# A change to a kernel

A Trainium2 kernel in raw Bass. Each change is traced through the code before it is run; then its result is given, and at the end why.

## The inputs

From the reference program:

~~~python
kernel_name = 'mk_conv_attn_hybrid_d4_conv_nchw384_r4_3f19fc'
~~~

The reference program's inputs, by name, type and shape:

~~~text
x: float32 [16, 96, 16, 16]
L0_conv_qkv_w: float32 [288, 96]
L0_conv_proj_w: float32 [96, 96]
L0_conv_proj_b: float32 [96]
L1_conv_Wq: float32 [96, 96]
L1_conv_Wk: float32 [96, 96]
L1_conv_Wv: float32 [96, 96]
L1_conv_head_w: float32 [6, 6]
L1_conv_gamma: float32 [6]
L1_conv_beta: float32 [6]
L1_conv_projW: float32 [96, 96]
L1_conv_projb: float32 [96]
L2_attn_w_attn: float32 [96, 288]
L2_attn_w_proj: float32 [96, 96]
L2_ffn_W1: float32 [384, 96]
L2_ffn_b1: float32 [384]
L2_ffn_W2: float32 [96, 384]
L2_ffn_b2: float32 [96]
L3_attn_qkv_w: float32 [288, 96]
L3_attn_qkv_b: float32 [288]
L3_attn_out_w: float32 [96, 96]
L3_attn_out_b: float32 [96]
L3_ffn_gate_w: float32 [96, 4]
L3_ffn_gate_b: float32 [4]
L3_ffn_w1: float32 [4, 96, 384]
L3_ffn_b1: float32 [4, 384]
L3_ffn_w2: float32 [4, 384, 96]
L3_ffn_b2: float32 [4, 96]
~~~

## The kernel

This version passes the check below. Parts that the changes do not touch are left out, as marked.

~~~python
import numpy as np
from contextlib import ExitStack
import concourse.bass as bass
from concourse import mybir
F32 = mybir.dt.float32
BF16 = mybir.dt.bfloat16
F32R = mybir.dt.float32r
ALU = mybir.AluOpType
ACT = mybir.ActivationFunctionType
AX = mybir.AxisListType
B, C, HH, WW = 16, 96, 16, 16
N = HH * WW
P = 128
NT = B * N // P
TPI = N // P
SB = 8
M = (HH // SB) * (WW // SB)
H0 = 8
NH, HD = 6, 16
QS = HD ** -0.5
HID = 4 * C
NJ = HID // P
NG = 5
GI = B // NG
GT = GI * N
NE = 4
QB = 128.0
QEPS = 1e-5
STK = 16 * 6
START = 1
NEG = -1e30
ONE = C
W96 = [("l0_q", C), ("l0_k", C), ("l0_v", C), ("l0_p", C), ("l0_pb", 1),
       ("l1_q", C), ("l1_k", C), ("l1_v", C), ("l1_hw", NH), ("l1_p", C),
# ... lines 35 to 41 left out
def columns(parts):
    at, where = 0, {}
    for name, n in parts:
        where[name] = (at, at + n)
        at += n
    return where, at
NORM = {"gn0": 1, "gn1": 2, "ln2": 3, "lnf2": 4, "ln3": 5, "lnf3": 6}
TURN = {"ln2": 0, "lnf2": 8, "ln3": 16, "lnf3": 24}
LOOP_ADDS = {"xb": B + 2, "q_ps": B + 2, "hi": B + 2, "lo": B + 2, "stacked": STK * (B + 2), "v_ps": B + 1, "v_sb": B + 1,
# ... lines 51 to 54 left out
def hybrid_kernel(nc, x_d, w96_d, w128_d, out_d):
    ctx = ExitStack()
    with ctx:
        def sb(name, shape, dt=F32):
            return ctx.enter_context(nc.sbuf_tensor(name, shape, dt))
        sems = {}
        def sg(name):
            if name not in sems:
                sems[name] = ctx.enter_context(nc.semaphore(name))
            return sems[name]
        def own(l, what):
            return sg(f"l1_{what}" if l == 1 else f"causal_{what}")
        def upto(l, what, count):
            return own(l, what), count + (LOOP_ADDS[what] if l == 3 else 0)
        mix_d = nc.dram_tensor("l1_mix", [B, NH, N, HD], F32, kind="Internal").ap()
# ... lines 70 to 72 left out
        xn = sb("xn", [P, (B + 2) * N])
        tok_all = sb("tok", [P, TPI + NT, C])
        tok = tok_all[:, TPI:, :]
        on_all = sb("on", [P, TPI + NT, C])
        on = on_all[:, TPI:, :]
        big = sb("big", [P, NJ * NG * GT])
# ... lines 79 to 89 left out
        qk = sb("qk", [P, 2, NH, 2, N], F32R)
        vh = sb("vh", [P, 2, TPI, NH, 2 * HD])
        nmax = sb("nmax", [P, 2, 2, TPI])
        rsum = sb("rsum", [P, 2, 2, TPI])
        rrec = sb("rrec", [P, 2, 2, TPI])
        ee = sb("ee", [P, 2, 2, TPI, N])
        ots = sb("ots", [P, 2, N])
        junk = sb("junk", [P, N])
        sqj = sb("sqj", [P, 2, TPI * N])
        ssq = sb("ssq", [P, 2, NH])
        ssqa = sb("ssqa", [P, B, NH])
        h3 = sb("h3", [P, 4, 512])
        ysc = sb("ysc", [P, NE, C])
        ps = ctx.enter_context(nc.psum_tensor("ps", [P, 8, 512], F32))
        def wa(name, rows=P):
            a, b = C96[name]
            return w96[0:rows, a:b]
        def wb(name, rows=P):
            a, b = C128[name]
            return w128[0:rows, a:b]
        ident = wb("ident")
        def last_dim(ap, n):
            return ap.unsqueeze(ap.ndim).broadcast_to(list(ap.shape) + [n])
        def mid_dim(ap, at, n):
            shape = list(ap.shape)
            return ap.unsqueeze(at).broadcast_to(shape[:at] + [n] + shape[at:])
# ... lines 116 to 130 left out
        qh = big[:, 7168:7168 + 2 * NH * N].rearrange("p (a h t) -> p a h t", a=2, h=NH)
        y1 = big[:, :].rearrange("p (j t) -> p j t", j=NJ)
        y2 = on
        amax = sb("amax", [P, 4, NG])
        gate = sb("gate", [P, 2, NT, NE])
        cmp = sb("cmp", [P, 6, NT])
        gsel = sb("gsel", [P, NE, NT])
        block = ctx.enter_context(nc.Block())
        def scores_cols(l, qc):
            return N if l == 1 else P * (qc + 1)
        def blocks(l):
            return [(q, t) for t in range(TPI) for q in range(TPI) if l == 1 or t <= q]
        @block.sync
        def _(sp):
            half = B * N // 4
            for i in range(4):
                sp.dma_start(xc[:, i * half:(i + 1) * half], x_d[:, i * half:(i + 1) * half]).then_inc(sg(f"x_loaded{i}"), 16)
            sp.dma_start(w128[:, :], w128_d).then_inc(sg("w128_loaded"), 16)
            sp.dma_start(w96[:, :], w96_d).then_inc(sg("w96_loaded"), 16)
            on_v = on[:, :, :].rearrange("p (i q) (g d) -> p i q g d", q=TPI, d=HD)
            for i in range(B):
                sp.wait_ge(sg("l1_out"), i // 4 + 1)
                for q in range(TPI):
                    sp.dma_start(mix_d[i, :, q * P:(q + 1) * P, :].rearrange("g q d -> q g d"),
                                 on_v[:, i, q]).then_inc(sg(f"l1_stored{i // 4}"), 16)
            flat = mix_d.rearrange("i g q d -> (i g q d)").rearrange("(t p c) -> p t c", p=P, c=C)
            for r in range(4):
                sp.wait_ge(sg(f"l1_stored{r}"), 16 * TPI * 4)
                sp.dma_start(tok[:, r * 8:(r + 1) * 8, :], flat[:, r * 8:(r + 1) * 8, :]).then_inc(sg(f"l1_mixed{r}"), 16)
            for l in (2, 3):
                def stack(n, par):
                    for part, moves in ((hi, ((0, 0, 2), (1, 0, 1), (2, 1, 2))), (lo, ((3, 0, 2), (2, 0, 1), (1, 1, 2)))):
                        sp.wait_ge(*upto(l, "hi" if part is hi else "lo", n + 1))
                        for t, a0, a1 in moves:
                            sp.dma_start(qk[t * HD:(t + 1) * HD, par, :, a0:a1, :].bitcast(F32),
                                         part[:, a0:a1, :].bitcast(F32)).then_inc(own(l, "stacked"), 16)
                stack(0, 0)
                stack(1, 1)
                with sp.Fori(0, B // 2) as it:
                    for par in range(2):
                        stack(it * 2 + (par + 2), par)
                sp.wait_ge(*upto(l, "stacked", STK * (B + 2)))
            with sp.Fori(0, NT // 4) as t:
                sp.wait_ge(sg("moe_block"), t + 1)
                sp.dma_start(out_d[:, bass.ds(t * 4, 4), :], tok[:, bass.ds(t * 4, 4), :]).then_inc(sg("stored"), 16)
            sp.wait_ge(sg("stored"), 16 * (NT // 4))
        @block.gpsimd
        def _(pool):
            nc.gpsimd.memset(ones[:, :], 1.0).then_inc(sg("ones_set"), 1)
            nc.gpsimd.memset(l0_bd, 0.0).then_inc(sg("bd_zeroed"), 1)
            nc.gpsimd.memset(xn[:, B * N:], 0.0).then_inc(sg("pad_zeroed"), 1)
            pool.wait_ge(sg("pad_zeroed"), 1)
            pool.sem_inc(sg("zeroed"), START)
            for n, t in enumerate((qh[C:P], xn[C:P, 0:B * N], xb[C:P], kh[C:P], ots[:, :, :], vh[:, :, :, :, :], qk[:, :, :, :, :].bitcast(F32),
                      tok_all[:, 0:TPI, :], on_all[:, 0:TPI, :])):
                pool.wait_ge(sg("zeroed"), START + n)
                nc.gpsimd.memset(t, 0.0).then_inc(sg("zeroed"), 1)
            pool.wait_ge(sg("zeroed"), START + 9)
            for n, t in enumerate((xn[ONE:ONE + 1, :], xb[ONE:ONE + 1, :, :], ots[ONE:ONE + 1, :, :])):
                nc.gpsimd.memset(t, 1.0).then_inc(sg("ones_rows"), 1)
                pool.wait_ge(sg("ones_rows"), n + 1)
            pool.wait_ge(sg("w128_loaded"), 16)
            nc.gpsimd.tensor_copy(identb[:, :], ident).then_inc(sg("bf_consts"), 1)
            nc.gpsimd.tensor_copy(maskb[:, :], wb("mask")).then_inc(sg("bf_consts"), 1)
            pool.wait_ge(sg("pad_zeroed"), 1)
            def stage(l, n, par):
                pool.wait_ge(sg("pad_zeroed"), 1)
                nc.gpsimd.tensor_copy(xb[0:C, par, :], xn[0:C, bass.ds(n * N, N)]).then_inc(own(l, "xb"), 1)
            def mix(l, n, par):
                pool.wait_ge(sg("l1_q_sb"), n + 1)
                for g in range(NH):
                    last = nc.gpsimd.tensor_tensor(qh[0:C, par, g, :], qs[:, :], wa("l1_hw", C)[:, g:g + 1].broadcast_to([C, N]), ALU.mult)
                last.then_inc(sg("l1_qmix"), 1)
            for l in (1, 2, 3):
                pool.wait_ge(sg(f"l{l}_xn"), 1)
                pool.wait_ge(sg("w96_loaded"), 16)
                for n in range(2):
                    stage(l, n, n)
                if l == 1:
                    for n in range(2):
                        mix(l, n, n)
                with pool.Fori(0, B // 2) as it:
                    for par in range(2):
                        i = it * 2 + par
                        pool.wait_ge(*upto(l, "v_ps", i + 1))
                        stage(l, i + 2, par)
                        if l == 1:
                            pool.wait_ge(sg("l1_s_ps"), i * 3 + 3)
                            mix(l, i + 2, par)
                if l == 2:
                    for k in range(2):
                        pool.wait_ge(sg(f"f2_amax{k}"), 1)
                        nc.gpsimd.partition_all_reduce(amax[:, 2 * k + 1, :], amax[:, 2 * k, :], P,
                                                       bass.bass_isa.ReduceOp.max).then_inc(sg(f"f2_gmax{k}"), 1)
        @block.scalar
        def _(act):
            for name in ["l1_et0", "l1_et1", "causal_et1", "moe_h"]:
                act.sem_inc(sg(name), START)
            def norm_sqrt(name, rows, cols):
                act.wait_ge(sg("norm_ve"), NORM[name])
                nc.scalar.activation(st[0:rows, 3, 0:cols], st[0:rows, 2, 0:cols], ACT.Sqrt).then_inc(sg("norm_sd"), 1)
# ... lines 232 to 236 left out
            act.wait_ge(sg("l0_logit"), 1)
            nc.scalar.activation(aff[:, :, :], a0[:, :, :], ACT.Exp, scale=C ** -0.5).then_inc(sg("l0_exp"), 1)
            nc.scalar.activation(st[:, 5, :], st[:, 4, :], ACT.Exp, scale=-C ** -0.5).then_inc(sg("l0_exp"), 1)
            act.wait_ge(sg("l0_qkv_ps"), 1)
            nc.scalar.activation(qkv0[:, :, :], ps[0:C, 2, 0:3 * B * M].rearrange("p (a b) -> p a b", a=3), ACT.Copy).then_inc(sg("l0_qkv"), 1)
            act.wait_ge(sg("l0_sc"), 1)
            nc.scalar.activation(pr2[:, :, :, :], pr[:, :, :, :], ACT.Exp, scale=(C // H0) ** -0.5).then_inc(sg("l0_sexp"), 1)
            act.wait_ge(sg("l0_proj_ps"), 1)
            nc.scalar.activation(s64[:, 5, :], ps[0:C, 0, 0:B * M], ACT.Identity, bias=wa("l0_pb", C)).then_inc(sg("l0_stf2"), 1)
            act.wait_ge(sg("l0_stft_ps"), 1)
            nc.scalar.activation(stft[:, :], ps[0:B * M, 1, 0:C], ACT.Copy).then_inc(sg("l0_stft"), 1)
            for g in range(8):
                act.wait_ge(sg("l0_at_ps"), g + 1)
                nc.scalar.activation(l0_at[:, g * 512:(g + 1) * 512], ps[0:B * M, 4 + g % 2, :], ACT.Copy).then_inc(sg("l0_at"), 1)
            def copy_probs(l, k, h, hh):
                w = len(blocks(l)) * P
                act.wait_ge(*upto(l, "tr", START + 2 * k + hh + 1))
                nc.scalar.activation(et[:, h, 0:w], ps[:, 4 + hh, 0:w], ACT.Copy).then_inc(own(l, f"et{hh}"), 1)
            def exps(l, k, kp):
                act.wait_ge(*upto(l, "max", k + 1))
                if not isinstance(k, int):
                    act.wait_ge(*upto(l, "tr", START + 2 * k - 2))
                    if l == 1:
                        act.wait_ge(sg("l1_ssq"), START + k - 1)
                for hh in range(2):
                    for qc in range(TPI):
                        w = scores_cols(l, qc)
                        src = ps[:, 2 * kp + hh, qc * N:qc * N + w]
                        last = nc.scalar.activation(ee[:, kp, hh, qc, 0:w], src, ACT.Exp, bias=nmax[:, kp, hh, qc:qc + 1],
                                                    accum_out=rsum[:, kp, hh, qc:qc + 1])
                    last.then_inc(own(l, "exp"), 1)
            def queries(l, n, par):
                act.wait_ge(*upto(l, "q_ps", n + 1))
                if l == 1:
                    if not isinstance(n, int) or n > 0:
                        act.wait_ge(sg("l1_qmix"), n)
                    nc.scalar.activation(qs[:, :], ps[0:C, 7, 0:N], ACT.Copy, scale=QS).then_inc(sg("l1_q_sb"), 1)
                    nc.scalar.activation(kh[0:C, par, :], ps[0:C, 7, N:2 * N], ACT.Copy).then_inc(sg("l1_k_sb"), 1)
                else:
                    if not isinstance(n, int) or n > 0 or l == 3:
                        act.wait_ge(*upto(l, "stacked", n * STK))
                    nc.scalar.activation(hi[:, :, :], ps[0:C, 7, :].rearrange("p (a t) -> p a t", a=2), ACT.Copy).then_inc(own(l, "hi"), 1)
            def outputs_to_sbuf(l, i):
                act.wait_ge(*upto(l, "av", i + 2))
                nc.scalar.activation(ots[0:C, :, :], ps[0:C, 6, :].rearrange("p (a t) -> p a t", a=2), ACT.Copy).then_inc(own(l, "ot"), 1)
            for l in (1, 2, 3):
                if l == 1:
                    norm_sqrt("gn1", C, B)
                else:
                    norm_sqrt(f"ln{l}", P, NT)
                    for g in range(8):
                        act.wait_ge(sg("ln_t_ps"), TURN[f"ln{l}"] + g + 1)
                        nc.scalar.activation(xn[0:C, g * 512:(g + 1) * 512], ps[0:C, 4 + g % 4, :], ACT.Copy).then_inc(sg("xn_copied"), 1)
                    act.wait_ge(sg("xn_copied"), TURN[f"ln{l}"] + 8)
                    act.sem_inc(sg(f"l{l}_xn"), 1)
                queries(l, 0, 0)
                queries(l, 1, 1)
                exps(l, 0, 0)
                with act.Fori(0, B // 2) as it:
                    for j in range(6):
                        k, u, i, par = it * 6 + j, j % 3, it * 2 + j // 3, j // 3
                        exps(l, k + 1, (j + 1) % 2)
                        if u == 0:
                            outputs_to_sbuf(l, i - 1)
                        if l == 1:
                            copy_probs(l, k, 2 * u, 0)
                        copy_probs(l, k, 2 * u + 1, 1)
                        if u == 1:
                            queries(l, i + 2, par)
                outputs_to_sbuf(l, B - 1)
                if l == 1:
                    act.wait_ge(sg("l1_var"), 1)
                    nc.scalar.activation(st[:, 0:3, :], st[:, 3:6, :], ACT.Sqrt).then_inc(sg("l1_sd"), 1)
                    for g in range(8):
                        act.wait_ge(sg("l1_mt_ps"), g + 1)
                        nc.scalar.activation(xn[0:C, g * 512:(g + 1) * 512], ps[0:C, 4 + g % 2, :], ACT.Copy).then_inc(sg("l1_mt"), 1)
                if l == 2:
                    act.wait_ge(sg("f2_z"), 1)
                    for g in range(NG):
                        n = HID // NG
                        nc.scalar.activation(wa("f2_w1", C)[:, g * n:(g + 1) * n], wa("f2_w1", C)[:, g * n:(g + 1) * n], ACT.Sign,
                                             bias=s64[:, 1, g:g + 1]).then_inc(sg("f2_w1s"), 1)
                    for g in range(NG):
                        n = C // NG
                        v = wb("f2_w2").rearrange("p (j o) -> p j o", j=NJ)[:, :, g * n:(g + 1) * n]
                        nc.scalar.activation(v, v, ACT.Sign, bias=amax[:, 3, g:g + 1]).then_inc(sg("f2_w2s"), 1)
                    norm_sqrt("lnf2", P, NT)
                    for g in range(8):
                        act.wait_ge(sg("ln_t_ps"), TURN["lnf2"] + g + 1)
                        nc.scalar.activation(xn[0:C, g * 512:(g + 1) * 512], ps[0:C, 4 + g % 4, :], ACT.Copy).then_inc(sg("xn_copied"), 1)
                    act.sem_inc(sg("f2_y1"), 6)
                    with act.Fori(0, NG) as g:
                        for b in range(2):
                            for j in range(NJ):
                                act.wait_ge(sg("f2_y1_ps"), g * 6 + (b * NJ + j + 1))
                                nc.scalar.activation(y1[:, j, bass.ds(g * GT + b * (GT // 2), GT // 2)], ps[:, b * NJ + j, 0:GT // 2],
                                                     ACT.Copy).then_inc(sg("f2_y1"), 1)
# ... lines 334 to 337 left out
            for g in range(8):
                act.wait_ge(sg("ln_t_ps"), TURN["lnf3"] + g + 1)
                nc.scalar.activation(xn[0:C, g * 512:(g + 1) * 512], ps[0:C, 4 + g % 4, :], ACT.Copy).then_inc(sg("xn_copied"), 1)
            act.wait_ge(sg("f3_gl"), 1)
            nc.scalar.activation(gate[:, 1, :, :], gate[:, 0, :, :], ACT.Exp).then_inc(sg("f3_gexp"), 1)
            with act.Fori(0, NT // 4) as t:
                for s in range(NE * NJ):
                    act.wait_ge(sg("moe_h_ps"), t * (NE * NJ) + (s + 1))
                    nc.scalar.activation(h3[:, s % 4, :], ps[:, 4 + s % 4, :], ACT.Gelu).then_inc(sg("moe_h"), 1)
        @block.tensor
        def _(pe):
            for name in ["l1_tr", "causal_tr"]:
                pe.sem_inc(sg(name), START)
            mm = nc.tensor.matmul
            def group_sums(name):
                pe.wait_ge(sg("gn_mv"), NORM[name])
                mm(ps[0:C, 0, 0:B], wb("avg3", C), chmv[0:C, 0:B, 0], start=True, stop=True).then_inc(sg("gn_mg"), 1)
                pe.wait_ge(sg("gn_e"), NORM[name])
                mm(ps[0:C, 0, B:2 * B], wb("avg3", C), st[0:C, 1, 0:B], start=True, stop=True).then_inc(sg("gn_vg"), 1)
            def normed_to_channels(name):
                for g in range(8):
                    pe.wait_ge(sg("ln_tn"), TURN[name] + g + 1)
                    if g >= 4:
                        pe.wait_ge(sg("xn_copied"), TURN[name] + g - 3)
                    for t in range(4):
                        last = nc.tensor.transpose(ps[0:C, 4 + g % 4, t * P:(t + 1) * P], on[:, g * 4 + t, :], ident)
                    last.then_inc(sg("ln_t_ps"), 1)
            def tiles_to_channels(src, ready, done, freed, nbank):
                for g in range(8):
                    if ready is not None:
                        ready(g)
                    if g >= nbank:
                        pe.wait_ge(freed, g - nbank + 1)
                    for t in range(4):
                        last = nc.tensor.transpose(ps[0:C, 4 + g % nbank, t * P:(t + 1) * P], src[:, g * 4 + t, :], ident)
                    last.then_inc(done, 1)
# ... lines 374 to 381 left out
                    last = nc.tensor.transpose(ps[:, 4 + g % 2, t * C:(t + 1) * C], xn[0:C, a:a + P], wb("ident", C)[:, 0:C])
# ... lines 383 to 407 left out
            nc.tensor.transpose(ps[0:B * M, 1, 0:C], s64[:, 5, :], wb("ident", C)[:, 0:C]).then_inc(sg("l0_stft_ps"), 1)
# ... lines 409 to 438 left out
            def project_qk(l, n, par):
                pe.wait_ge(*upto(l, "xb", n + 1))
                if not isinstance(n, int) or n > 0:
                    pe.wait_ge(*upto(l, "v_sb", n))
                mm(ps[0:C, 7, 0:N], wa(f"l{l}_q"), xb[:, par, :], start=True, stop=True)
                mm(ps[0:C, 7, N:2 * N], wa(f"l{l}_k"), xb[:, par, :], start=True, stop=True).then_inc(own(l, "q_ps"), 1)
            def parts_ready(l, n):
                for what in ("q_sb", "k_sb") if l == 1 else ("hi", "lo"):
                    if l == 1:
                        pe.wait_ge(sg(f"l1_{what}"), n + 1)
                    else:
                        pe.wait_ge(*upto(l, what, n + 1))
            def project_v(l, n, par):
                for t in range(TPI):
                    last = mm(ps[:, 7, t * C:(t + 1) * C], xb[:, par, t * P:(t + 1) * P], wa(f"l{l}_v"), start=True, stop=True)
                last.then_inc(own(l, "v_ps"), 1)
# ... lines 455 to 460 left out
                            last = nc.tensor.transpose(ps[:, 6, a:a + C], ots[0:C, g, q * P:(q + 1) * P], wb("ident", C)[:, 0:C])
# ... lines 462 to 467 left out
            def keys_ready(l, n):
                if l == 1:
                    pe.wait_ge(sg("l1_qmix"), n + 1)
                    pe.wait_ge(sg("l1_k_sb"), n + 1)
                else:
                    pe.wait_ge(*upto(l, "stacked", (n + 1) * STK))
            for l in (1, 2, 3):
# ... lines 475 to 481 left out
                if l > 1:
                    pe.wait_ge(sg(f"l{l}_xn"), 1)
                    pe.wait_ge(sg(f"l{l}_wq"), 1)
                mm(ps[0:C, 6, :], ident[:, 0:C], xn[:, B * N:(B + 2) * N], start=True, stop=True).then_inc(own(l, "av"), 1)
                project_qk(l, 0, 0)
                parts_ready(l, 0)
# ... lines 488 to 492 left out
                with pe.Fori(0, B // 2) as it:
                    for j in range(6):
# ... lines 495 to 499 left out
                        for hh in range(2):
                            pe.wait_ge(*upto(l, "norm", 2 * k + (hh + 1)))
                            pe.wait_ge(*upto(l, f"et{hh}", START + k))
                            for b, (qc, tc) in enumerate(blocks(l)):
                                last = nc.tensor.transpose(ps[:, 4 + hh, b * P:(b + 1) * P], ee[:, j % 2, hh, qc, tc * P:(tc + 1) * P], ident)
                            last.then_inc(own(l, "tr"), 1)
                        if u == 0:
                            parts_ready(l, i + 1)
# ... lines 508 to 511 left out
                        if u == 2:
                            pe.wait_ge(*upto(l, "added", i + 1))
                            pe.wait_ge(*upto(l, "v_sb", i + 1))
                            for hh in range(2):
                                pe.wait_ge(*upto(l, f"et{hh}", START + k + 1))
                            for g in range(2):
                                for tc in range(TPI):
# ... lines 519 to 523 left out
                outputs(l, B - 1)
                pe.wait_ge(*upto(l, "max", 3 * B + 2))
                pe.wait_ge(*upto(l, "exp", 6 * B + 2))
                pe.wait_ge(*upto(l, "v_sb", B + 1))
# ... lines 528 to 550 left out
                if l == 2:
# ... lines 552 to 558 left out
                    with pe.Fori(0, NG) as g:
                        for b in range(2):
                            for j in range(NJ):
                                pe.wait_ge(sg("f2_y1"), g * 6 + (b * NJ + j + 1))
                                mm(ps[:, b * NJ + j, 0:GT // 2], wa("f2_w1")[:, j * P:(j + 1) * P],
                                   xn[:, bass.ds(g * GT + b * (GT // 2), GT // 2)], start=True, stop=True).then_inc(sg("f2_y1_ps"), 1)
                    pe.wait_ge(sg("f2_w2s"), NG)
                    pe.wait_ge(sg("f2_w2z"), 1)
# ... lines 567 to 581 left out
            last.then_inc(sg("f3_gl_ps"), 1)
            pe.wait_ge(sg("f3_gl"), 1)
            NS = NE * NJ
            def hidden(t, s):
                if s >= 4:
                    pe.wait_ge(sg("moe_h"), START + t * NS + (s - 3))
                mm(ps[:, 4 + s % 4, :], wa("f3_w1")[:, s * P:(s + 1) * P], xn[:, bass.ds(t * 512, 512)],
                   start=True, stop=True).then_inc(sg("moe_h_ps"), 1)
            with pe.Fori(0, NT // 4) as t:
                for s in range(NS + 2):
                    if s < NS:
                        if s < 4:
                            pe.wait_ge(sg("moe_h"), START + t * NS)
                        hidden(t, s)
                    if s >= 2:
                        r = s - 2
                        e, j = r // NJ, r % NJ
                        pe.wait_ge(sg("moe_h"), START + t * NS + (r + 1))
                        for q in range(4):
                            if r == 0:
                                pe.wait_ge(sg("moe_y"), START + t * 4)
                            last = mm(ps[:, q, e * C:(e + 1) * C], h3[:, r % 4, q * P:(q + 1) * P],
                                      wb("f3_w2")[:, r * C:(r + 1) * C], start=(j == 0), stop=(j == NJ - 1))
                last.then_inc(sg("moe_y_ps"), 1)
        @block.vector
        def _(dve):
            for name in ["l1_ssq", "causal_et0", "moe_y"]:
                dve.sem_inc(sg(name), START)
            V = nc.vector
            chain = [0]
            def link(ins):
                chain[0] += 1
                ins.then_inc(sg("dve_chain"), 1)
                dve.wait_ge(sg("dve_chain"), chain[0])
# ... lines 616 to 698 left out
            def maxima(l, k, kp):
                dve.wait_ge(*upto(l, "s_ps", k + 1))
                if l == 1:
                    src = ps[:, 2 * kp:2 * kp + 2, :].rearrange("p h (q t) -> p (h q) t", q=TPI)
                    last = V.tensor_reduce(out=nmax[:, kp, :, :].rearrange("p h q -> p (h q)"), in_=src, axis=AX.X, op=ALU.max, negate=True)
                else:
                    for qc in range(TPI):
                        last = V.tensor_reduce(out=nmax[:, kp, :, qc], in_=ps[:, 2 * kp:2 * kp + 2, qc * N:qc * N + scores_cols(l, qc)],
                                               axis=AX.X, op=ALU.max, negate=True)
                last.then_inc(own(l, "max"), 1)
            def keys(l, n):
                if l > 1:
                    dve.wait_ge(*upto(l, "hi", n + 1))
                    if not isinstance(n, int) or n > 0 or l == 3:
                        dve.wait_ge(*upto(l, "stacked", n * STK))
                    V.tensor_tensor(lo[:, :, :], ps[0:C, 7, :].rearrange("p (a t) -> p a t", a=2), hi[:, :, :].bitcast(F32), ALU.subtract).then_inc(own(l, "lo"), 1)
            def values(l, n, par):
                dve.wait_ge(*upto(l, "v_ps", n + 1))
                if not isinstance(n, int):
                    dve.wait_ge(*upto(l, "ot", n))
                src = ps[:, 7, 0:TPI * C].rearrange("p (t h d) -> p t h d", t=TPI, d=HD)
                V.tensor_copy(vh[:, par, :, :, 0:HD], src).then_inc(own(l, "v_sb"), 1)
            def add_outputs(l, i):
                dve.wait_ge(*upto(l, "out_ps", i + 2))
                if l == 1:
                    for q in range(TPI):
                        src = ps[:, 6, q * 2 * C:(q + 1) * 2 * C].rearrange("p (h d) -> p h d", d=2 * HD)[:, :, 0:HD]
                        dst = on_all[:, TPI + i * TPI + q, :] if isinstance(i, int) else on_all[:, bass.ds(i * TPI + (TPI + q), 1), :].rearrange("p a c -> p (a c)")
                        last = V.tensor_copy(dst.rearrange("p (h d) -> p h d", d=HD), src)
                else:
                    tv = tok_all[:, bass.ds(i * TPI + TPI, TPI), :]
                    last = V.tensor_tensor(tv, ps[:, 6, 0:TPI * C].rearrange("p (t c) -> p t c", c=C), tv, ALU.add)
                last.then_inc(own(l, "added"), 1)
            def normalise(l, k, kp):
                dve.wait_ge(*upto(l, "exp", 2 * k + 2))
                V.reciprocal(rrec[:, kp, :, :], rsum[:, kp, :, :]).then_inc(own(l, "rec"), 1)
                dve.wait_ge(*upto(l, "rec", k + 1))
                for hh in range(2):
                    for qc in range(TPI):
                        v = ee[:, kp, hh, qc, 0:scores_cols(l, qc)]
                        last = V.tensor_scalar(v, v, rrec[:, kp, hh, qc:qc + 1], None, ALU.mult)
                    last.then_inc(own(l, "norm"), 1)
            for l in (1, 2, 3):
                if l == 1:
# ... lines 743 to 746 left out
                    link(V.tensor_scalar(st[0:C, 7, 0:B], st[0:C, 7, 0:B], float(N), None, ALU.mult))
                    V.tensor_copy(xsr, last_dim(st[0:C, 7, 0:B], P)).then_inc(sg("l1_xsum"), 1)
                else:
                    layer_norm(f"ln{l}")
                if l > 1:
                    V.tensor_scalar(wa(f"l{l}_q"), wa(f"l{l}_q"), QS, None, ALU.mult).then_inc(sg(f"l{l}_wq"), 1)
                keys(l, 0)
                values(l, 0, 0)
                keys(l, 1)
                maxima(l, 0, 0)
                maxima(l, 1, 1)
                normalise(l, 0, 0)
                with dve.Fori(0, B // 2) as it:
                    for j in range(6):
                        k, u, par = it * 6 + j, j % 3, j // 3
                        i, npar = it * 2 + par, 1 - par
                        maxima(l, k + 2, j % 2)
                        if l > 1:
                            w = len(blocks(l)) * P
                            dve.wait_ge(*upto(l, "tr", START + 2 * k + 1))
                            V.tensor_copy(et[:, 2 * u, 0:w], ps[:, 4, 0:w]).then_inc(own(l, "et0"), 1)
                        else:
                            dve.wait_ge(sg("l1_norm"), 2 * k + 2)
                            dve.wait_ge(sg("l1_ssq"), START + k)
                            for hh in range(2):
                                a = ee[:, j % 2, hh, :, :].rearrange("p q t -> p (q t)")
                                last = V.tensor_tensor_reduce(out=sqj[:, hh, :], in0=a, in1=a, scale=1.0, scalar=0.0, op0=ALU.mult,
                                                              op1=ALU.add, accum_out=ssq[:, par, 2 * u + hh:2 * u + hh + 1])
                            last.then_inc(sg("l1_ssq"), 1)
                            if u == 2:
                                dve.wait_ge(sg("l1_ssq"), START + k + 1)
                                V.tensor_copy(ssqa[:, bass.ds(i, 1), :].rearrange("p a h -> p (a h)"), ssq[:, par, :]).then_inc(sg("l1_ssqa"), 1)
                        normalise(l, k + 1, (j + 1) % 2)
                        if u == 0:
                            values(l, i + 1, npar)
                            add_outputs(l, i - 1)
# ... lines 783 to 839 left out
                    def quant_scale(k):
                        dve.wait_ge(sg(f"f2_gmax{k}"), 1)
                        link(V.tensor_scalar(amax[:, 2 * k + 1, :], amax[:, 2 * k + 1, :], QEPS, None, ALU.add))
                        link(V.reciprocal(amax[:, 2 * k, :], amax[:, 2 * k + 1, :]))
                        link(V.tensor_scalar(amax[:, 2 * k, :], amax[:, 2 * k, :], QB, None, ALU.mult))
# ... lines 845 to 892 left out
            link(V.tensor_scalar(st[:, 0, :], st[:, 0, :], 1e-9, None, ALU.add))
            link(V.reciprocal(st[:, 1, :], st[:, 0, :]))
            link(V.tensor_tensor(gl, ge, last_dim(st[:, 1, :], NE), ALU.mult))
            with dve.Fori(0, NT // 4) as t:
                dve.wait_ge(sg("moe_y_ps"), t + 1)
                for q in range(4):
                    tile = t * 4 + q
                    V.tensor_tensor(ysc[:, :, :], ps[:, q, 0:NE * C].rearrange("p (e c) -> p e c", e=NE),
                                    wb("f3_b2").rearrange("p (e c) -> p e c", e=NE), ALU.add).then_inc(sg("moe_y"), 1)
                    dve.wait_ge(sg("moe_y"), START + tile + 1)
                    V.tensor_tensor(ysc[:, :, :], ysc[:, :, :], last_dim(gate[:, 0, bass.ds(tile, 1), :].rearrange("p a e -> p (a e)"), C), ALU.mult).then_inc(sg("moe_w"), 1)
                    dve.wait_ge(sg("moe_w"), tile + 1)
                    V.tensor_reduce(out=junk[:, 0:C], in_=ysc[:, :, :].rearrange("p e c -> p c e"), axis=AX.X, op=ALU.add).then_inc(sg("moe_s"), 1)
                    dve.wait_ge(sg("moe_s"), tile + 1)
                    tv = tok[:, bass.ds(tile, 1), :].rearrange("p a c -> p (a c)")
                    last = V.tensor_tensor(tv, junk[:, 0:C], tv, ALU.add)
                last.then_inc(sg("moe_block"), 1)
def kernel(**inputs):
    from concourse import bacc
    from concourse.bass_utils import run_bass_kernel_spmd
    def get(name):
        return np.asarray(inputs[name])
    def heads_apart(w, bias=None):
        out = np.zeros((P, 2, C), w.dtype)
        out[:C].reshape(3, 2 * HD, 2, C)[:, :HD] = w.reshape(2, 3, HD, C).transpose(1, 2, 0, 3)
        if bias is not None:
            out[ONE, 0] = bias
        return out
    def with_bias(w, bias):
        return np.concatenate([w, bias.reshape(1, -1)])
    d0 = C // H0
    w0 = get("L0_conv_qkv_w").reshape(H0, 3, d0, C)
    w2, w3, b3 = get("L2_attn_w_attn"), get("L3_attn_qkv_w").T, get("L3_attn_qkv_b")
    def by_width(w):
        return w.reshape(-1, NH, HD).transpose(0, 2, 1).reshape(-1, C)
    parts96 = {
        "l0_q": w0[:, 0].reshape(C, C).T, "l0_k": w0[:, 1].reshape(C, C).T, "l0_v": w0[:, 2].reshape(C, C).T,
        "l0_p": get("L0_conv_proj_w").T, "l0_pb": get("L0_conv_proj_b")[:, None],
        "l1_q": get("L1_conv_Wq").T, "l1_k": get("L1_conv_Wk").T, "l1_v": get("L1_conv_Wv").T,
        "l1_hw": np.repeat(get("L1_conv_head_w").T, HD, axis=0), "l1_p": with_bias(get("L1_conv_projW").T, get("L1_conv_projb")),
        "l2_q": by_width(w2[:, :C]), "l2_k": by_width(w2[:, C:2 * C]), "l2_v": w2[:, 2 * C:], "l2_p": heads_apart(get("L2_attn_w_proj")),
        "f2_w1": with_bias(get("L2_ffn_W1").T, get("L2_ffn_b1")),
        "l3_q": by_width(with_bias(w3[:, :C], b3[:C])), "l3_k": by_width(with_bias(w3[:, C:2 * C], b3[C:2 * C])), "l3_v": with_bias(w3[:, 2 * C:], b3[2 * C:]),
        "l3_p": heads_apart(get("L3_attn_out_w").T, get("L3_attn_out_b")),
        "f3_gate": with_bias(get("L3_ffn_gate_w"), get("L3_ffn_gate_b")),
        "f3_w1": with_bias(get("L3_ffn_w1").transpose(1, 0, 2).reshape(C, NE * HID), get("L3_ffn_b1")),
    }
    def rows(v):
        return np.broadcast_to(v.reshape(1, -1), (P, v.size))
    def padded(m):
        out = np.zeros((P, m.shape[1]), m.dtype)
        out[:m.shape[0]] = m
        return out
    f = np.float32
    parts128 = {
        "ident": np.eye(P, dtype=f),
        "avg3": padded(np.kron(np.eye(32, dtype=f), np.full((3, 3), 1 / 3, f))),
        "sum12": padded(np.kron(np.eye(H0, dtype=f), np.ones((d0, d0), f))),
        "mask": np.triu(np.full((P, P), NEG, f), 1),
        "l1_gamma": rows(get("L1_conv_gamma")), "l1_beta": rows(get("L1_conv_beta")),
        "f2_w2": get("L2_ffn_W2").T.reshape(NJ, P, C).transpose(1, 0, 2).reshape(P, -1),
        "f2_b2": rows(get("L2_ffn_b2")),
        "f3_w2": get("L3_ffn_w2").reshape(NE * NJ, P, C).transpose(1, 0, 2).reshape(P, -1), "f3_b2": rows(get("L3_ffn_b2")),
    }
    arrays = {
        "x_in": np.ascontiguousarray(get("x").transpose(1, 0, 2, 3).reshape(C, B * N)),
        "w96_in": np.ascontiguousarray(np.concatenate([padded(parts96[n].reshape(len(parts96[n]), -1)) for n, _ in W96], axis=1)),
        "w128_in": np.ascontiguousarray(np.concatenate([parts128[n].reshape(P, -1) for n, _ in W128], axis=1)),
    }
    nc = bacc.Bacc("TRN2", target_bir_lowering=False, num_devices=1)
    args = [nc.dram_tensor(n, a.shape, mybir.dt.from_np(a.dtype), kind="ExternalInput").ap() for n, a in arrays.items()]
    out = nc.dram_tensor("out", [P, NT, C], F32, kind="ExternalOutput").ap()
    hybrid_kernel(nc, *args, out)
    got = run_bass_kernel_spmd(nc, [arrays], core_ids=[0]).results[0]["out"]
    return np.ascontiguousarray(got.transpose(1, 0, 2).reshape(B, N, C).transpose(0, 2, 1)).reshape(B, C, HH, WW)
~~~

## The check

Each version is built for the chip and then run in the instruction-level simulator with its race detector on. The run must end, and the outputs must be finite and agree with the reference within bounds. A version can fail by a data race, a semaphore race, a deadlock, NaN or inf, wrong values, a read of memory that it has not written, or a refusal by the build. The simulator fills memory that was never written with NaN and refuses most reads of bytes that still belong to an earlier tile.

## Change 1, to the kernel above

~~~diff
--- before.py
+++ after.py
@@ -28,6 +28,7 @@
 QEPS = 1e-5
 STK = 16 * 6
 START = 1
+TR0 = 3
 NEG = -1e30
 ONE = C
 W96 = [("l0_q", C), ("l0_k", C), ("l0_v", C), ("l0_p", C), ("l0_pb", 1),
@@ -92,14 +93,13 @@
         nmax = sb("nmax", [P, 2, 2, TPI])
         rsum = sb("rsum", [P, 2, 2, TPI])
         rrec = sb("rrec", [P, 2, 2, TPI])
-        ee = sb("ee", [P, 2, 2, TPI, N])
+        ee = sb("ee", [P, 3, 2, TPI, N])
         ots = sb("ots", [P, 2, N])
         junk = sb("junk", [P, N])
+        sqa = sb("sqa", [P, TPI * N])
         sqj = sb("sqj", [P, 2, TPI * N])
         ssq = sb("ssq", [P, 2, NH])
         ssqa = sb("ssqa", [P, B, NH])
-        h3 = sb("h3", [P, 4, 512])
-        ysc = sb("ysc", [P, NE, C])
         ps = ctx.enter_context(nc.psum_tensor("ps", [P, 8, 512], F32))
         def wa(name, rows=P):
             a, b = C96[name]
@@ -131,6 +131,12 @@
         qh = big[:, 7168:7168 + 2 * NH * N].rearrange("p (a h t) -> p a h t", a=2, h=NH)
         y1 = big[:, :].rearrange("p (j t) -> p j t", j=NJ)
         y2 = on
+        ysc = big[:, 2048:2048 + 4 * NE * C].rearrange("p (q e c) -> p q e c", q=4, e=NE)
+        yred = big[:, 3584:3584 + 4 * C].rearrange("p (q c) -> p q c", q=4)
+        h3 = big[:, 4096:4096 + 4 * 512].rearrange("p (s t) -> p s t", s=4)
+        qk_f = qk[:, :, :, :, :].rearrange("p a h b x -> p (a h b x)")
+        xhl = qk_f[:, 0:2048].rearrange("p (a b t) -> p a b t", a=2, b=2)
+        w1hl = qk_f[:, 2048:2048 + 2 * NE * HID].rearrange("p (b x) -> p b x", b=2)
         amax = sb("amax", [P, 4, NG])
         gate = sb("gate", [P, 2, NT, NE])
         cmp = sb("cmp", [P, 6, NT])
@@ -217,6 +223,11 @@
                         if l == 1:
                             pool.wait_ge(sg("l1_s_ps"), i * 3 + 3)
                             mix(l, i + 2, par)
+                if l == 3:
+                    pool.wait_ge(*upto(l, "max", 3 * B + 2))
+                    nc.gpsimd.tensor_copy(w1hl[:, 0, :], wa("f3_w1")).then_inc(sg("f3_whi"), 1)
+                    pool.wait_ge(sg("f3_whi"), 1)
+                    nc.gpsimd.tensor_tensor(w1hl[:, 1, :], wa("f3_w1"), w1hl[:, 0, :].bitcast(F32), ALU.subtract).then_inc(sg("f3_wlo"), 1)
                 if l == 2:
                     for k in range(2):
                         pool.wait_ge(sg(f"f2_amax{k}"), 1)
@@ -250,19 +261,19 @@
                 nc.scalar.activation(l0_at[:, g * 512:(g + 1) * 512], ps[0:B * M, 4 + g % 2, :], ACT.Copy).then_inc(sg("l0_at"), 1)
             def copy_probs(l, k, h, hh):
                 w = len(blocks(l)) * P
-                act.wait_ge(*upto(l, "tr", START + 2 * k + hh + 1))
+                act.wait_ge(*upto(l, "tr", TR0 + 2 * k + hh + 1))
                 nc.scalar.activation(et[:, h, 0:w], ps[:, 4 + hh, 0:w], ACT.Copy).then_inc(own(l, f"et{hh}"), 1)
-            def exps(l, k, kp):
+            def exps(l, k, kp, ke):
                 act.wait_ge(*upto(l, "max", k + 1))
                 if not isinstance(k, int):
-                    act.wait_ge(*upto(l, "tr", START + 2 * k - 2))
+                    act.wait_ge(*upto(l, "tr", TR0 + 2 * k - 4))
                     if l == 1:
-                        act.wait_ge(sg("l1_ssq"), START + k - 1)
+                        act.wait_ge(sg("l1_ssq"), TR0 + k - 2)
                 for hh in range(2):
                     for qc in range(TPI):
                         w = scores_cols(l, qc)
                         src = ps[:, 2 * kp + hh, qc * N:qc * N + w]
-                        last = nc.scalar.activation(ee[:, kp, hh, qc, 0:w], src, ACT.Exp, bias=nmax[:, kp, hh, qc:qc + 1],
+                        last = nc.scalar.activation(ee[:, ke, hh, qc, 0:w], src, ACT.Exp, bias=nmax[:, kp, hh, qc:qc + 1],
                                                     accum_out=rsum[:, kp, hh, qc:qc + 1])
                     last.then_inc(own(l, "exp"), 1)
             def queries(l, n, par):
@@ -291,16 +302,20 @@
                     act.sem_inc(sg(f"l{l}_xn"), 1)
                 queries(l, 0, 0)
                 queries(l, 1, 1)
-                exps(l, 0, 0)
+                exps(l, 0, 0, 0)
                 with act.Fori(0, B // 2) as it:
                     for j in range(6):
                         k, u, i, par = it * 6 + j, j % 3, it * 2 + j // 3, j // 3
-                        exps(l, k + 1, (j + 1) % 2)
+                        exps(l, k + 1, (j + 1) % 2, (u + 1) % 3)
                         if u == 0:
                             outputs_to_sbuf(l, i - 1)
                         if l == 1:
                             copy_probs(l, k, 2 * u, 0)
                         copy_probs(l, k, 2 * u + 1, 1)
+                        if l == 1 and u == 2:
+                            act.wait_ge(sg("l1_norm"), 2 * k + 2)
+                            nc.scalar.activation(sqa[:, :], ee[:, u, 1, :, :].rearrange("p q t -> p (q t)"), ACT.Square,
+                                                 accum_out=ssq[:, par, NH - 1:NH]).then_inc(sg("l1_ssq_act"), 1)
                         if u == 1:
                             queries(l, i + 2, par)
                 outputs_to_sbuf(l, B - 1)
@@ -347,7 +362,7 @@
         @block.tensor
         def _(pe):
             for name in ["l1_tr", "causal_tr"]:
-                pe.sem_inc(sg(name), START)
+                pe.sem_inc(sg(name), TR0)
             mm = nc.tensor.matmul
             def group_sums(name):
                 pe.wait_ge(sg("gn_mv"), NORM[name])
@@ -501,7 +516,7 @@
                             pe.wait_ge(*upto(l, "norm", 2 * k + (hh + 1)))
                             pe.wait_ge(*upto(l, f"et{hh}", START + k))
                             for b, (qc, tc) in enumerate(blocks(l)):
-                                last = nc.tensor.transpose(ps[:, 4 + hh, b * P:(b + 1) * P], ee[:, j % 2, hh, qc, tc * P:(tc + 1) * P], ident)
+                                last = nc.tensor.transpose(ps[:, 4 + hh, b * P:(b + 1) * P], ee[:, u, hh, qc, tc * P:(tc + 1) * P], ident)
                             last.then_inc(own(l, "tr"), 1)
                         if u == 0:
                             parts_ready(l, i + 1)
@@ -582,31 +597,38 @@
             last.then_inc(sg("f3_gl_ps"), 1)
             pe.wait_ge(sg("f3_gl"), 1)
             NS = NE * NJ
-            def hidden(t, s):
+            def hidden(t, par, s):
                 if s >= 4:
                     pe.wait_ge(sg("moe_h"), START + t * NS + (s - 3))
-                mm(ps[:, 4 + s % 4, :], wa("f3_w1")[:, s * P:(s + 1) * P], xn[:, bass.ds(t * 512, 512)],
-                   start=True, stop=True).then_inc(sg("moe_h_ps"), 1)
-            with pe.Fori(0, NT // 4) as t:
-                for s in range(NS + 2):
-                    if s < NS:
-                        if s < 4:
-                            pe.wait_ge(sg("moe_h"), START + t * NS)
-                        hidden(t, s)
-                    if s >= 2:
-                        r = s - 2
-                        e, j = r // NJ, r % NJ
-                        pe.wait_ge(sg("moe_h"), START + t * NS + (r + 1))
-                        for q in range(4):
-                            if r == 0:
-                                pe.wait_ge(sg("moe_y"), START + t * 4)
-                            last = mm(ps[:, q, e * C:(e + 1) * C], h3[:, r % 4, q * P:(q + 1) * P],
-                                      wb("f3_w2")[:, r * C:(r + 1) * C], start=(j == 0), stop=(j == NJ - 1))
-                last.then_inc(sg("moe_y_ps"), 1)
+                for n, (w, x) in enumerate(((0, 0), (0, 1), (1, 0))):
+                    last = mm(ps[:, 4 + s % 4, :], w1hl[:, w, s * P:(s + 1) * P], xhl[:, par, x, :],
+                              start=(n == 0), stop=(n == 2))
+                last.then_inc(sg("moe_h_ps"), 1)
+            pe.wait_ge(sg("f3_wlo"), 1)
+            with pe.Fori(0, NT // 8) as it:
+                for par in range(2):
+                    t = it * 2 + par
+                    pe.wait_ge(sg("moe_x"), 2 * t + 2)
+                    for s in range(NS + 2):
+                        if s < NS:
+                            if s < 4:
+                                pe.wait_ge(sg("moe_h"), START + t * NS)
+                            hidden(t, par, s)
+                        if s >= 2:
+                            r = s - 2
+                            e, j = r // NJ, r % NJ
+                            pe.wait_ge(sg("moe_h"), START + t * NS + (r + 1))
+                            for q in range(4):
+                                if r == 0:
+                                    pe.wait_ge(sg("moe_y"), t * 4 + (q + 1))
+                                last = mm(ps[:, q, e * C:(e + 1) * C], h3[:, r % 4, q * P:(q + 1) * P],
+                                          wb("f3_w2")[:, r * C:(r + 1) * C], start=(j == 0), stop=(j == NJ - 1))
+                    last.then_inc(sg("moe_y_ps"), 1)
         @block.vector
         def _(dve):
-            for name in ["l1_ssq", "causal_et0", "moe_y"]:
-                dve.sem_inc(sg(name), START)
+            dve.sem_inc(sg("causal_et0"), START)
+            dve.sem_inc(sg("l1_ssq"), TR0)
+            dve.sem_inc(sg("moe_y"), 4)
             V = nc.vector
             chain = [0]
             def link(ins):
@@ -729,13 +751,13 @@
                     tv = tok_all[:, bass.ds(i * TPI + TPI, TPI), :]
                     last = V.tensor_tensor(tv, ps[:, 6, 0:TPI * C].rearrange("p (t c) -> p t c", c=C), tv, ALU.add)
                 last.then_inc(own(l, "added"), 1)
-            def normalise(l, k, kp):
+            def normalise(l, k, kp, ke):
                 dve.wait_ge(*upto(l, "exp", 2 * k + 2))
                 V.reciprocal(rrec[:, kp, :, :], rsum[:, kp, :, :]).then_inc(own(l, "rec"), 1)
                 dve.wait_ge(*upto(l, "rec", k + 1))
                 for hh in range(2):
                     for qc in range(TPI):
-                        v = ee[:, kp, hh, qc, 0:scores_cols(l, qc)]
+                        v = ee[:, ke, hh, qc, 0:scores_cols(l, qc)]
                         last = V.tensor_scalar(v, v, rrec[:, kp, hh, qc:qc + 1], None, ALU.mult)
                     last.then_inc(own(l, "norm"), 1)
             for l in (1, 2, 3):
@@ -755,7 +777,7 @@
                 keys(l, 1)
                 maxima(l, 0, 0)
                 maxima(l, 1, 1)
-                normalise(l, 0, 0)
+                normalise(l, 0, 0, 0)
                 with dve.Fori(0, B // 2) as it:
                     for j in range(6):
                         k, u, par = it * 6 + j, j % 3, j // 3
@@ -763,20 +785,21 @@
                         maxima(l, k + 2, j % 2)
                         if l > 1:
                             w = len(blocks(l)) * P
-                            dve.wait_ge(*upto(l, "tr", START + 2 * k + 1))
+                            dve.wait_ge(*upto(l, "tr", TR0 + 2 * k + 1))
                             V.tensor_copy(et[:, 2 * u, 0:w], ps[:, 4, 0:w]).then_inc(own(l, "et0"), 1)
                         else:
                             dve.wait_ge(sg("l1_norm"), 2 * k + 2)
-                            dve.wait_ge(sg("l1_ssq"), START + k)
-                            for hh in range(2):
-                                a = ee[:, j % 2, hh, :, :].rearrange("p q t -> p (q t)")
+                            dve.wait_ge(sg("l1_ssq"), TR0 + k)
+                            for hh in range(1 if u == 2 else 2):
+                                a = ee[:, u, hh, :, :].rearrange("p q t -> p (q t)")
                                 last = V.tensor_tensor_reduce(out=sqj[:, hh, :], in0=a, in1=a, scale=1.0, scalar=0.0, op0=ALU.mult,
                                                               op1=ALU.add, accum_out=ssq[:, par, 2 * u + hh:2 * u + hh + 1])
                             last.then_inc(sg("l1_ssq"), 1)
                             if u == 2:
-                                dve.wait_ge(sg("l1_ssq"), START + k + 1)
+                                dve.wait_ge(sg("l1_ssq"), TR0 + k + 1)
+                                dve.wait_ge(sg("l1_ssq_act"), i + 1)
                                 V.tensor_copy(ssqa[:, bass.ds(i, 1), :].rearrange("p a h -> p (a h)"), ssq[:, par, :]).then_inc(sg("l1_ssqa"), 1)
-                        normalise(l, k + 1, (j + 1) % 2)
+                        normalise(l, k + 1, (j + 1) % 2, (u + 1) % 3)
                         if u == 0:
                             values(l, i + 1, npar)
                             add_outputs(l, i - 1)
@@ -893,20 +916,28 @@
             link(V.tensor_scalar(st[:, 0, :], st[:, 0, :], 1e-9, None, ALU.add))
             link(V.reciprocal(st[:, 1, :], st[:, 0, :]))
             link(V.tensor_tensor(gl, ge, last_dim(st[:, 1, :], NE), ALU.mult))
-            with dve.Fori(0, NT // 4) as t:
-                dve.wait_ge(sg("moe_y_ps"), t + 1)
-                for q in range(4):
-                    tile = t * 4 + q
-                    V.tensor_tensor(ysc[:, :, :], ps[:, q, 0:NE * C].rearrange("p (e c) -> p e c", e=NE),
-                                    wb("f3_b2").rearrange("p (e c) -> p e c", e=NE), ALU.add).then_inc(sg("moe_y"), 1)
-                    dve.wait_ge(sg("moe_y"), START + tile + 1)
-                    V.tensor_tensor(ysc[:, :, :], ysc[:, :, :], last_dim(gate[:, 0, bass.ds(tile, 1), :].rearrange("p a e -> p (a e)"), C), ALU.mult).then_inc(sg("moe_w"), 1)
-                    dve.wait_ge(sg("moe_w"), tile + 1)
-                    V.tensor_reduce(out=junk[:, 0:C], in_=ysc[:, :, :].rearrange("p e c -> p c e"), axis=AX.X, op=ALU.add).then_inc(sg("moe_s"), 1)
-                    dve.wait_ge(sg("moe_s"), tile + 1)
-                    tv = tok[:, bass.ds(tile, 1), :].rearrange("p a c -> p (a c)")
-                    last = V.tensor_tensor(tv, junk[:, 0:C], tv, ALU.add)
-                last.then_inc(sg("moe_block"), 1)
+            def split(t, par):
+                x = xn[:, bass.ds(t * 512, 512)]
+                V.tensor_copy(xhl[:, par, 0, :], x).then_inc(sg("moe_x"), 1)
+                dve.wait_ge(sg("moe_x"), 2 * t + 1)
+                V.tensor_tensor(xhl[:, par, 1, :], x, xhl[:, par, 0, :].bitcast(F32), ALU.subtract).then_inc(sg("moe_x"), 1)
+            split(0, 0)
+            with dve.Fori(0, NT // 8) as it:
+                for par in range(2):
+                    t = it * 2 + par
+                    split(t + 1, 1 - par)
+                    dve.wait_ge(sg("moe_y_ps"), t + 1)
+                    for q in range(4):
+                        V.tensor_tensor(ysc[:, q], ps[:, q, 0:NE * C].rearrange("p (e c) -> p e c", e=NE),
+                                        wb("f3_b2").rearrange("p (e c) -> p e c", e=NE), ALU.add).then_inc(sg("moe_y"), 1)
+                    dve.wait_ge(sg("moe_y"), t * 4 + 8)
+                    V.tensor_tensor(ysc[:, :, :, :].rearrange("p q e c -> p (q e) c"), ysc[:, :, :, :].rearrange("p q e c -> p (q e) c"),
+                                    last_dim(gate[:, 0, bass.ds(t * 4, 4), :].rearrange("p q e -> p (q e)"), C), ALU.mult).then_inc(sg("moe_w"), 1)
+                    dve.wait_ge(sg("moe_w"), t + 1)
+                    V.tensor_reduce(out=yred[:, :, :], in_=ysc[:, :, :, :].rearrange("p q e c -> p q c e"), axis=AX.X, op=ALU.add).then_inc(sg("moe_s"), 1)
+                    dve.wait_ge(sg("moe_s"), t + 1)
+                    tv = tok[:, bass.ds(t * 4, 4), :]
+                    V.tensor_tensor(tv, yred[:, :, :], tv, ALU.add).then_inc(sg("moe_block"), 1)
 def kernel(**inputs):
     from concourse import bacc
     from concourse.bass_utils import run_bass_kernel_spmd
~~~

### Trace

1. Inventory in diff order.
 - `TR0 = 3` is added.
 - `ee` goes from 2 to 3 slots and `sqa` is new. `h3` and `ysc` stop being tensors of their own.
 - `ysc`, `yred` and `h3` become views of `big` (columns 2048–3583, 3584–3967, 4096–6143). `xhl` and `w1hl` become views of `qk` (flat 0–2047 and 2048–5119).
 - Pool, l == 3: waits on `max`, writes `w1hl`, increments `f3_whi` and `f3_wlo`.
 - ACT: new constants for `tr` and `l1_ssq`, `ee` indexed by `ke`, and a new Square into `sqa` and `ssq[:, par, 5]` (`l1_ssq_act`).
 - PE: `tr` seeded with 3, transposes read `ee[:, u]`, and the MoE hidden layer is three matmuls on `w1hl`/`xhl` in banks 4–7, with new `moe_x` and `moe_y` waits.
 - DVE: new seeds, `normalise` with `ke`, one square fewer at u == 2, `split`, and batched MoE output.

2. Space. `ee` grows 4096 B and `sqa` adds 2048 B per partition. `h3` frees 8192 B and `ysc` 1536 B, so the total falls. `qk` holds 2·6·2·256 = 6144 elements; `w1hl` ends at 2048 + 2·4·384 = 5120. `big` holds 3·5·768 = 11520. All views are in bounds.

3. Is an `ee` slot reused too early? `exps(k')` writes slot k' mod 3, last used by k'-3. PE's transposes for k'-3 bring `tr` to 3 + 2(k'-3) + 2 = 2k'-1, and the wait is `TR0 + 2 * k - 4` = 2k'-1. For k'=1 it asks 1 against seed 3; for k'=3 it asks 5, reached after unit 0; for k'=48 it asks 95, unit 45's value. For `l1_ssq`, the wait 3+k'-2 = k'+1 equals 3+(k'-3)+1. Exact in both cases.

4. `rsum` and `nmax` still have two slots, and the `tr` wait is now looser by one unit. Can `exps(k')` overwrite `rsum[:, kp]` before `reciprocal` for k'-2 reads it? `exps(k')` waits for `max` k'+1. DVE runs `maxima(k')` in unit k'-2, after `normalise(k'-2)` in unit k'-3, and that `normalise` itself waits on `rec` k'-1. The `max` wait therefore covers the read. `nmax` is overwritten by `maxima(k')` only after `normalise(k'-2)` has waited for `exp` 2(k'-2)+2. Both are ordered.

5. The ACT Square. At u == 2 it reads `ee[:, 2, 1]` after `l1_norm` 2k+2, which is unit k's second half. DVE now squares only hh=0 there, so column 5 has one writer. The copy to `ssqa` waits `l1_ssq_act` i+1, one increment per image. ACT's rewrite of that column two images later follows `exps` waits on `l1_ssq` values that DVE raises after the earlier copy. The next ACT write to slot 2, `exps(k+3)`, waits for `max` k+4, which DVE raises after its `l1_ssq_act` wait of unit k. Nothing open here.

6. MoE banks. `moe_y` is seeded 4 and PE asks t·4+q+1: for t=0, 1..4; for t=1, q=0, 5, meaning DVE has read bank 0 of block 0; for t=7, q=3, 32, meaning block 6 is fully read. DVE's multiply waits 4t+8, which is the seed plus all four adds of block t. `moe_w` and `moe_s` count once per block. `moe_block` gets one increment per block, as the store expects.

7. `split`. PE asks `moe_x` 2t+2, the subtract of block t. `split(t+1, 1-par)` overwrites block t-1's slot; DVE has already passed `moe_y_ps` ≥ t, whose increment sits on the last matmul of block t-1. In the last trip t+1 = 8 reads `xn` columns 4096–4607, inside 18·256 = 4608; they were zeroed, with a ones row, at the start. Both matmul operands are F32R views written as F32R, and the subtraction reads the high part as F32 after a wait.

8. `h3` and `ysc` in `big`. Earlier views of `big` are partly in left-out lines, so their exact overlap is not visible. ACT writes `h3` after `moe_h_ps`, behind all of PE's attention matmuls, since the Trainium skill on TensorE states that matmuls complete in program order. DVE writes `ysc` after `moe_y_ps`.

9. `w1hl` over `qk`. Who touches flat 2048–5119 in layer 3? Parity 0 of `qk` is flat 0–3071 and parity 1 is 3072–6143. `w1hl[:, 0]` is 2048–3583 and `w1hl[:, 1]` is 3584–5119, so both reach into parity 1. PE reads `qk` for scores, and SP's DMAs write it in `stack(n, par)`.
 The reads: Pool waits `max` 3B+2 = 50. `max` counts 2 before the loop plus 48 in it, and `maxima(49)` waits for `s_ps` 50. All 50 score units have then been read, and those belong to images 0 to 16.
 The writes: SP calls `stack(0)`, `stack(1)`, then `stack(it * 2 + (par + 2), par)`; the last trip, it=7, gives n=16 and n=17. `stack(17, 1)` issues six DMAs into `qk[0:96, 1]`, flat 3072–6143, rows that `w1hl` also holds.

10. Does anything order `stack(17)` before Pool's copy? It starts once `hi` and `lo` reach 18. ACT makes that `hi` in `queries(l, i + 2, par)` at i=15, u == 1, unit 46. The place of DVE's matching `keys` is left out. Its completion shows only in `stacked` = 96·18, plus the layer offset.
 Printed waiters: ACT's `queries(17)` waits for 17·STK; `keys` the same; PE's `keys_ready(l, n)` waits (n+1)·STK, and scores 48 and 49 need only image 16, so 17·STK. The full 18·STK is awaited by SP itself after its loop. Pool waits on `v_ps` up to 16 and on `max` 50, neither of which follows from image 17's stack.
 The Trainium skill's DMA page says only the full completion count shows that data has landed, so even an issued DMA is not finished. Unit 47's maxima come just after unit 46's `hi`, so the DMAs may be in flight or unissued when Pool starts.

11. Could a left-out line close it? It would have to be a wait for image 17's stack on PE or DVE before unit 49's score or maximum. The score-unit lines are left out, but the printed `keys_ready`, for the image being scored, does not require it. A wait in PE's tail comes after `max` 50 and would not hold Pool back. `xhl` is safe: flat 0–2047 is parity 0 only, whose last stack (16) was awaited.

12. Weighing. The counts for `ee`, `rsum`, `ssq`, `moe_y` and `moe_x` close. The one open place is Pool's write of `w1hl` against `stack(17, 1)`: two writes to flat 3072–5119 of rows 0–95 with no semaphore between them. It would be met before any use of the weights, and if the DMAs land last, expert weights would also be corrupted. The forecast is a data race on `qk`.

Verdict before the run: it fails with a data race (chance of passing: 14 in 100).

### Result

The version failed with a data race.

~~~text
RaceCondition: Single-core race (core 0)
WRITE(qk) without proper synchronization with prior op WRITE(qk) that updates causal_stacked to 3376, but this WRITE only waited on causal_stacked >= 3360. The prior op is SDMA packets on HWDGE queue of SP (qSPDynamicHW) engines 0,1,2,3,4,5,6,7,8,9,10,11,12,13,14,15 (#252 on engine 0).
Prior Instruction I-196 :  SP DMACopy wait:S[causal_hi]>=R[SP_tmp_193] out=[dt.float32@qk_set+3072:[[6144, 16], [512, 6], [1, 512]]] in=[dt.float32@hi_set:[[512, 96], [1, 1], [1, 512]]] queue=qSPDynamicHW mode=Copy oob_is_err=True cce_op=AluOpType.bypass single_packet=False ant_dge_precooked=False  update:S[causal_stacked]+=16
Current Instruction I-430 :  PL TensorCopy wait:S[causal_max]>=100 out=[dt.float32r@qk_set+2048:[[6144, 128], [1, 1536]]] in=[dt.float32@w96_set+2123:[[3659, 128], [1, 1536]]]  update:S[f3_whi]++1
~~~

## Trying a fix

Step 10 found it. `causal_stacked` 3376 is layer 3's count for 17 images, 3360, plus the first DMA of `stack(17, 1)`, I-196. Pool's I-430 waits only for `causal_max` 100. A repair can make Pool await all 18 stacks before writing `w1hl`.

~~~diff
--- before.py
+++ after.py
@@ -226,4 +226,5 @@
                 if l == 3:
                     pool.wait_ge(*upto(l, "max", 3 * B + 2))
+                    pool.wait_ge(*upto(l, "stacked", STK * (B + 2)))
                     nc.gpsimd.tensor_copy(w1hl[:, 0, :], wa("f3_w1")).then_inc(sg("f3_whi"), 1)
                     pool.wait_ge(sg("f3_whi"), 1)
~~~

The added wait asks for 1728 + 1728 = 3456, the total that SP itself awaits, so every DMA into `qk` has landed before Pool's copy; the kept `max` wait covers PE's score reads. SP's stacks need nothing from this copy, so no cycle arises. The views `h3`, `ysc` and `yred` in `big`, whose earlier users are partly left out, and the numerics of the split weights could hide a second fault; the counts traced so far make a pass likely. Chance of passing: 86 in 100.

The patched version passed the check.

The run confirms that the added wait removes the race and that the build and outputs pass; the patched version was not run on a chip. The patch cures the fault and keeps the whole change. It gives up only the overlap of Pool's two weight writes with image 17's DMAs. Pool's wait is not the only possible repair: the layout could instead keep `w1hl` in memory that no stack fills (not tried).

## Why change 1 failed

The deciding rule comes from the Trainium skill's DMA page: only the full completion count shows that the data has landed. SP's own wait for that count holds back SP, not Pool.

Before the change no such wait was needed: the hidden layer read `wa("f3_w1")` directly, so no weights were stored where the last prefetched stack lands.

A chip could be harmed: a DMA landing late overwrites expert weights in rows 0 to 63 (not run).

The trace in hindsight. The forecast was right: step 9 found the overlap and step 10 decided it by counting 17·STK known against 18·STK needed.

Step 9 is false in "six DMAs into `qk[0:96, 1]`": `t` in the moves runs 0 to 3 and `HD` is 16, so the rows are 0 to 63. Step 12 repeats this in "rows 0–95".

Step 10 is false in "It starts once `hi` and `lo` reach 18": `stack` issues its first three DMAs after the wait on `hi` alone, as I-196's wait on `causal_hi` shows, and only the other three also wait for `lo`. The missing order with Pool is the same.

Step 11 rested on left-out score lines; the result settles that none of them orders image 17's stack before Pool. Step 8 left the earlier views of `big` open, and the patched version, which differs from the failing one in the added wait alone, passed with them.

To carry over. When a buffer that DMAs fill is reused after a pipelined loop, count the prefetched fills as well as the consumed ones: a wait on the last consumer does not cover fills for images that are never scored. Put the new writer after the full completion count of every fill that touches its bytes, by its own wait or through another engine that awaited it.
